# A change to a kernel

A Trainium2 kernel in raw Bass. Each change is traced through the code before it is run; then its result is given, and at the end why.

## The inputs

The reference program's inputs, by name, type and shape:

~~~text
x: float32 [2, 256, 512]
ctx_4096: float32 [2, 512, 512]
L0_attn_Wq: float32 [512, 512]
L0_attn_Wk: float32 [512, 128]
L0_attn_Wv: float32 [512, 128]
L0_attn_Wo: float32 [512, 512]
L0_xattn_Wq: float32 [512, 512]
L0_xattn_bq: float32 [512]
L0_xattn_Wk: float32 [512, 512]
L0_xattn_bk: float32 [512]
L0_ffn_w_gate: float32 [1376, 512]
L0_ffn_w_up: float32 [1376, 512]
L0_ffn_w_down: float32 [512, 1376]
~~~

## The kernel

This version passes the check below. Parts that the changes do not touch are left out, as marked.

~~~python
from contextlib import ExitStack
import numpy as np
import concourse.bass as bass
from concourse import mybir
F32 = mybir.dt.float32
F32R = mybir.dt.float32r
F16 = mybir.dt.float16
BF16 = mybir.dt.bfloat16
ALU = mybir.AluOpType
ACT = mybir.ActivationFunctionType
AX = mybir.AxisListType
P = 128
B, T, D = 2, 256, 512
TT = B * T // P
KD = D // P
HEADS, KV, DH = 32, 8, 16
GROUP = HEADS // KV
NG = B * KV
# ... lines 19 to 23 left out
QK = (HEADS + KV) * DH
QKV = QK + KV * DH
# ... lines 26 to 32 left out
def decoder_layer(nc, x_d, ctx_d, ctxT_d, wqkv_d, wo_d, xwq_d, xwk_d, bq_d, bk_d,
                  gate_d, up_d, down_d, ident_d, mask_d, rope_d, out_d):
    stack = ExitStack()
    with stack:
        def sb(name, shape, dt=F32, where=stack):
            return where.enter_context(nc.sbuf_tensor(name, shape, dt))
        def sb_twice(name, shape, where=stack):
            first = ExitStack()
            plain = sb(name, shape, F32, first)
            first.close()
            return plain, sb(name + "_r", shape, F32R, where)
        def sem(name):
            return stack.enter_context(nc.semaphore(name))
# ... lines 46 to 76 left out
        identb = sb("identb", [P, P], BF16)
        maskb = sb("maskb", [P, P], BF16)
        maskf = sb("maskf", [P, P])
        rope = sb("rope", [P, 2, 2, DH])
# ... lines 81 to 91 left out
        vaug = sb("vaug", [P, TT, KV, 2 * DH])
# ... lines 93 to 101 left out
        mx = sb("mx", [P, 2, 2, 2, 2])
# ... lines 103 to 133 left out
        early = ExitStack()
        qs = sb("qs", [P, B, HEADS // 2, T], F32R, early)
        ks = sb("ks", [P, B, KV, T], F32R, early)
        prob = sb("prob", [P, 2, 6 * T], F32, early)
        early.close()
# ... lines 139 to 143 left out
        late = ExitStack()
        ctxT, ctx_n = [None] * B, [None] * B
        ctxT[0] = sb("ctxT0", [P, KD, CTX], F32, late)
        ctx_n[0] = sb("ctx_n0", [P, PT, D], F32, late)
        ctxT[1], ctxT1_r = sb_twice("ctxT1", [P, KD, CTX], late)
        ctx_n[1], ctx_n1_r = sb_twice("ctx_n1", [P, PT, D], late)
        gT1_hi = sb("gT1_hi", [P, KD, T], F32R, late)
        h_hi = sb("h_hi", [P, KD, B * T], F16, late)
        h_lo = sb("h_lo", [P, KD, B * T], F16, late)
        sb("late_spare", [P, KD * T], F32, late)
        gate_s = sb("gate_s", [P, 2, T], F32, late)
        inter = sb("inter", [P, 2, T], F32, late)
        in_hi = sb("in_hi", [P, 3, T], F16, late)
        in_lo = sb("in_lo", [P, 3, T], F16, late)
        late.close()
        later = ExitStack()
        xprobT_hi = sb("xprobT_hi", [P, 2, PT, P], F32R, later)
        xprobT_lo = sb("xprobT_lo", [P, 2, PT, P], F32R, later)
        later.close()
        sb("shared_places", [P, 60 * 256])
        ctx_tok[1] = sb("ctx_tok1", [P, 2, D])
        gT0 = sb("gT0", [P, KD, T])
        xprob = sb("xprob", [P, 2, CTX])
        xprobT = sb("xprobT", [P, 2, PT, P])
        ps = stack.enter_context(nc.psum_tensor("ps", [P, 8, D], F32))
        x_in = [sem(f"x_in{t}") for t in range(TT)]
        ident_in = sem("ident_in")
        wqkv_in = [sem(f"wqkv_in{k}") for k in range(KD)]
        const_in, xw_in, wo_in, raw_in = (
            sem("const_in"), sem("xw_in"), sem("wo_in"), sem("raw_in"))
        ones_placed, k_low_copied = sem("ones_placed"), sem("k_low_copied")
        k_placed, q_placed = [sem(f"k_placed{b}") for b in range(B)], [
            [sem(f"q_placed{b}{t}") for t in range(2)] for b in range(B)]
        ctxT_in, ctx_in = [sem(f"ctxT_in{b}") for b in range(B)], [sem(f"ctx_in{b}") for b in range(B)]
        m_placed = [sem("m_placed0"), sem("m_placed1")]
        out_stored = sem("out_stored")
        consts_set, bkbc_set, k_zeroed = sem("consts_set"), sem("bkbc_set"), sem("k_zeroed")
        q_zeroed = [sem("q_zeroed0"), sem("q_zeroed1")]
        dot_ready, c_ready, neground_set = sem("dot_ready"), sem("c_ready"), sem("neground_set")
        var_ready, rstd_ready, xn_ready = sem("var_ready"), sem("rstd_ready"), sem("xn_ready")
        shift_ready, xn_act = sem("shift_ready"), sem("xn_act")
        xnT_ps, xnT_high, xnT_low = sem("xnT_ps"), sem("xnT_high"), sem("xnT_low")
        angles_set = sem("angles_set")
        tab_ps, tab_sb, w_high, w_low = sem("tab_ps"), sem("tab_sb"), sem("w_high"), sem("w_low")
        qkv_ps, rope_read, roped_ready = sem("qkv_ps"), sem("rope_read"), sem("roped_ready")
        hi_ready, lo_ready = sem("hi_ready"), sem("lo_ready")
        vT_sb, v_ps, v_sb = sem("vT_sb"), sem("v_ps"), sem("v_sb")
        side_full = [sem(f"side_full{s}") for s in range(4)]
# ... lines 192 to 198 stand in the diff
            sem("abs_done"), sem("inv_ready"), sem("pool_whole"), sem("dve_whole"), sem("tern_ready"))
        tot_ready, dve_step = sem("tot_ready"), sem("dve_step")
        xnb_ready, hT_hi = sem("xnb_ready"), sem("hT_hi")
        gate_ps, up_ps, gate_sb, inter_ready, in_hi_ready, in_lo_ready = (
            sem("gate_ps"), sem("up_ps"), sem("gate_sb"), sem("inter_ready"),
            sem("in_hi_ready"), sem("in_lo_ready"))
        down_ps, out_ready = sem("down_ps"), sem("out_ready")
        def bank(n, width=D):
            return ps[:, n, 0:width]
        PAIR_BANK = (4, 6, 4)
        def packed(kind, w):
            if kind == 0:
                halves = w[:, 0:2 * P].rearrange("p (t c) -> p t c", t=2)
                return [halves[:, :, 0:64].rearrange("p t (d g) -> p t d g", g=KV), halves[:, :, 64:P]]
            return [w[:, at:at + P].rearrange("p (z e m) -> p z e m", z=2, m=8)
                    for at in (2 * P * kind, 2 * P * kind + P)]
        def loaded(kind, w):
            if kind == 0:
                return [w[:, D:QK].rearrange("p (g t d) -> p t d g", g=KV, t=2),
                        w[:, QK:QKV].rearrange("p (t c) -> p t c", t=2)]
            return [w[:, 0:D].rearrange("p (m z a t e) -> p a t z e m", z=2, a=2, t=2, e=8)[:, kind - 1, t]
                    for t in range(2)]
        def slots(g):
            first = 8 * (g % 2) + 2 * (g // 2)
            return slice(first, first + 2)
# ... lines 224 to 285 left out
        def column(piece):
            bank_of = 2 if piece == ("sum", 2) else 0
            return ps[:, bank_of, T:T + 1]
        def column_no(piece):
            return [COLUMN_AT[n] for n in COLUMNS].index(piece) + 1
        def beside(it, slot):
            return BESIDE[it][slot]
# ... lines 293 to 302 left out
        take_banks([p for it in range(NG) for slot in range(3) for p in beside(it, slot)] + beside(NG, 0), (0,))
        take_banks(beside(NG, 1) + beside(NG, 2) + [p for it in range(NG + 1, NG + 4) for slot in range(3)
                                                    for p in beside(it, slot)], (2, 3, 0))
        take_banks(AFTER, (1, 0))
        def side_bank(*piece):
            return ps[:, SIDE_BANKS[side_at[piece][0]], :]
# ... lines 309 to 324 left out
        def whole(eng, unit, w, c):
# ... lines 326 to 328 left out
            rows, at, n = chunks(w)[c]
            v = raw[0:rows, at:at + n]
            unit.tensor_scalar(v, v, inv[0:rows, w:w + 1], ROUND, ALU.mult, ALU.add
# ... lines 332 to 334 left out
        def _(sp):
# ... lines 336 to 349 left out
            for z in range(2):
                sp.dma_start(ks[64 * z + 6:64 * z + 7, :, :, :].bitcast(F32), ones[0:B * KV * T // P, :]
                             ).then_inc(ones_placed, 16)
            def scatter_k(b):
                for high, copies in ((True, (0, 2)), (False, (1,))):
# ... lines 355 to 357 left out
                    for c in copies:
                        for o in range(2):
                            src = (roped_hi if high else roped_lo)[:, 0, o, b * T:(b + 1) * T]
                            sp.dma_start(ks[2 * c + o:P:8, b, :, :].bitcast(F32), src.bitcast(F32)
                                         ).then_inc(k_placed[b], 16)
            def scatter_q(pair, b, o):
                if o == 0 and pair == 1:
                    sp.wait_ge(q_zeroed[b], 1)
                for high, copies in ((True, (0, 1)), (False, (2,))):
                    sp.wait_ge(hi_ready if high else lo_ready, 2 * pair + o + (1 if high else 0))
                    src = (roped_hi if high else roped_lo)[:, pair % 2, o, b * T:(b + 1) * T]
                    for c in copies:
                        sp.dma_start(qs[2 * c + o:P:8, b, 8 * (pair - 1):8 * pair, :].bitcast(F32), src.bitcast(F32)
# ... lines 371 to 381 left out
            def place_maxima(i):
                b, g = group(i)
                sp.wait_ge(m_sb, i + 1)
                for z in range(2):
                    sp.dma_start(qs[64 * z + 6:64 * z + 7, b, slots(g), :].bitcast(F32),
                                 mT[GROUP * z:GROUP * z + GROUP, i % 2, :].bitcast(F32)
                                 ).then_inc(m_placed[i % 2], 16)
            for i in range(NG):
# ... lines 390 to 397 left out
                if i == CTX_LOAD:
                    sp.wait_ge(sT_ps, KV)
# ... lines 400 to 415 left out
            sp.wait_ge(sT_ps, NG)
# ... lines 417 to 423 left out
        def _(pool):
            nc.gpsimd.memset(neghalf[:, :], -0.5).then_inc(consts_set, 1)
            nc.gpsimd.memset(ones[:, :], 1.0).then_inc(consts_set, 1)
            nc.gpsimd.memset(vaug[:, :, :, DH:2 * DH], 1.0).then_inc(consts_set, 1)
# ... lines 428 to 436 left out
            nc.gpsimd.memset(qs[:, 1, :, :].rearrange("p s q -> p (s q)").bitcast(F32), 0.0).then_inc(q_zeroed[1], 1)
# ... lines 438 to 440 left out
            for c in range(2):
                for z in range(2):
                    nc.gpsimd.tensor_copy(angles[:, c, :, z, :, :], rope[:, :, c, 8 * c:8 * c + 8].unsqueeze(
                        3).broadcast_to([P, 2, 8, 8])).then_inc(angles_set, 1)
            root(2)
            root(3)
            for n in range(3 * KD):
                kind, k = divmod(n, KD)
                pool.wait_ge(w_high, n + 1)
                low = wqkv_lo0[:, :] if k == 0 else wqkv_lo1[:, k - 1, :]
                for to, w, high in zip(packed(kind, low), loaded(kind, wqkv[:, k, :]), packed(kind, wqkv_hi[:, k, :])):
                    ins = nc.gpsimd.tensor_tensor(to, w, high.bitcast(F32), ALU.subtract)
                ins.then_inc(w_low, 1)
            pool.wait_ge(const_in, 16 * 4)
            pool.wait_ge(ident_in, 16)
            nc.gpsimd.tensor_copy(identb[:, :], ident[:, :]).then_inc(bkbc_set, 1)
            nc.gpsimd.tensor_copy(maskb[:, :], maskf[:, :]).then_inc(bkbc_set, 1)
            nc.gpsimd.tensor_copy(bqbc[:, :, :], bqk[:, 0, :].unsqueeze(2).broadcast_to([P, KD, 32])
                                  ).then_inc(bkbc_set, 1)
            nc.gpsimd.tensor_copy(bkbc[:, :, :], bqk[:, 1, :].unsqueeze(2).broadcast_to([P, KD, P])
                                  ).then_inc(bkbc_set, 1)
            def side(pieces):
                for piece in pieces:
                    if piece[0] == "whole":
                        whole(pool, nc.gpsimd, *piece[1:])
                    if piece[0] in ("wo", "xo"):
                        root(norm_no(1 if piece[0] == "wo" else 2, piece[1]))
# ... lines 468 to 475 stand in the diff
                        nc.gpsimd.affine_select(out=v, in_=v, compare_op=ALU.is_ge, fill=0.0, base=0,
                                                pattern=[[0, GROUP], [1, P]],
                                                channel_multiplier=-1).then_inc(causal_done, 1)
                side(beside(it, 0) + beside(it, 1) + beside(it, 2))
            side(AFTER)
        @block.scalar
        def _(act):
            act.dma_start(rope[:, :, :, :], rope_d).then_inc(const_in, 16)
            act.dma_start(maskf[:, :], mask_d).then_inc(const_in, 16)
            act.dma_start(bqk[:, 0, :], bq_d).then_inc(const_in, 16)
            act.dma_start(bqk[:, 1, :], bk_d).then_inc(const_in, 16)
            def tile_T(t):
                act.wait_ge(xnT_ps, t + 1)
                nc.scalar.copy(xnT_hi[:, :, t * P:(t + 1) * P],
                               bank(t).rearrange("p (k q) -> p k q", k=KD)).then_inc(xnT_high, 1)
            def normalise(t):
                act.wait_ge(shift_ready, t - 1)
                act.wait_ge(xnT_ps, t - 1)
                nc.scalar.activation(xn[:, t % 2, :], x[:, t, :], ACT.Identity, bias=shift[:, t:t + 1],
                                     scale=rstd[:, t:t + 1]).then_inc(xn_act, 1)
            def high_weights(kind, k):
                if kind == 0:
                    act.wait_ge(wqkv_in[k], 16)
                for to, w in zip(packed(kind, wqkv_hi[:, k, :]), loaded(kind, wqkv[:, k, :])):
                    ins = nc.scalar.copy(to, w)
# ... lines 501 to 511 left out
            def sum_abs(w, c):
                rows, at, n = chunks(w)[c]
                if c == 0:
                    act.wait_ge(raw_in, 16 * [KD, 2 * KD, 1 + 3 * KD][w])
                nc.scalar.activation(tern_target(w)[0:rows, at:at + n], raw[0:rows, at:at + n], ACT.Abs,
                                     accum_out=part[0:rows, w, c:c + 1]).then_inc(abs_done, 1)
            def ternary(w, c):
                rows, at, n = chunks(w)[c]
# ... lines 520 to 522 left out
                nc.scalar.activation(tern_target(w)[0:rows, at:at + n], raw[0:rows, at:at + n], ACT.Sign,
                                     bias=neground[0:rows, :]).then_inc(tern_ready, 1)
            def xattn_prob(t):
# ... lines 526 to 528 left out
                nc.scalar.activation(xprob[:, t % 2, :], side_bank("xs", t), ACT.Exp, bias=xnb[:, t:t + 1],
                                     scale=D ** -0.5, accum_out=xsum[:, t:t + 1]).then_inc(side_done("xs", t), 1)
            def ffn_gate(n):
# ... lines 532 to 536 left out
                nc.scalar.mul(gate_s[0:r, n % 2, :], ps[0:r, 0 + n % 2, 0:T], INTER_SCALE).then_inc(gate_sb, 1)
# ... lines 538 to 543 left out
            def side(pieces):
# ... lines 545 to 617 left out
            nc.scalar.mul(qs[:, 0, :, :].rearrange("p s q -> p (s q)"),
                          ones[:, 0:1].broadcast_to([P, HEADS // 2 * T]), 0.0).then_inc(q_zeroed[0], 1)
# ... lines 620 to 631 left out
            act.wait_ge(tab_ps, 1)
            nc.scalar.copy(tab[:, :, :], bank(2).rearrange("p (c q) -> p c q", c=2)).then_inc(tab_sb, 1)
            act.wait_ge(qkv_ps, 2)
            nc.scalar.copy(vT[64:P, :, :], ps[64:P, 4:6, :]).then_inc(vT_sb, 1)
            for k in range(KD):
                high_weights(2, k)
            high_keys()
            act.wait_ge(lo_ready, 1)
            nc.scalar.copy(roped_lo[64:P, 0, :, :], roped_lo[0:64, 0, :, :].bitcast(F32)).then_inc(k_low_copied, 1)
            act.wait_ge(v_ps, 1)
            nc.scalar.copy(vaug[:, :, :, 0:DH], bank(3).rearrange("p (t g d) -> p t g d", t=TT, g=KV)
                           ).then_inc(v_sb, 1)
            high_roped(1, 0)
            high_roped(1, 1)
            act.wait_ge(qkv_ps, 6)
            raw_k = raw[:, 0:KD * INNER].rearrange("p (k n) -> p k n", k=KD)
            for k in range(KD):
                act.dma_start(raw_k[:, k, :], gate_d[k * P:(k + 1) * P, :]).then_inc(raw_in, 16)
            side(BEFORE[0:1])
            high_roped(2, 0)
            side(BEFORE[1:2])
            high_roped(2, 1)
            for it in range(NG + 4):
                side(beside(it, 0))
                i = it - 2
                if 0 <= i < NG:
# ... lines 658 to 666 stand in the diff
                if 0 <= i < NG:
                    act.wait_ge(pv_ps, i + 1)
                    if i >= 2:
                        act.wait_ge(oT_ps, i - 1)
                    nc.scalar.copy(oT[:, i % 2, :], bank(7, T)).then_inc(pv_sb, 1)
                side(beside(it, 2))
            side(AFTER)
        @block.vector
        def _(dve):
            steps = [0]
            def link(ins):
                steps[0] += 1
                ins.then_inc(dve_step, 1)
                dve.wait_ge(dve_step, steps[0])
            def tile_of(n):
                return n if n < TT else 2 * ((n - TT) // 4) + n % 2
            def stats(n):
                s = n % 4
                link(nc.vector.bn_stats(stat[:, n % 2, :], x[:, tile_of(n), :]))
                link(nc.vector.bn_aggr(mv[:, s, :], stat[:, n % 2, :]))
                if n >= TT:
                    dve.wait_ge(rstd_ready, n - 1)
                nc.vector.tensor_scalar(veps[:, s:s + 1], mv[:, s, 1:2], EPS, None, ALU.add).then_inc(var_ready, 1)
            def normalise(n, transposed):
                s = n % 4
                dve.wait_ge(rstd_ready, n + 1)
# ... lines 693 to 695 left out
            def low_tile(t):
                dve.wait_ge(xnT_high, t + 1)
                cols = slice(t * P, (t + 1) * P)
                nc.vector.tensor_tensor(xnT_lo[:, :, cols], bank(t).rearrange("p (k q) -> p k q", k=KD),
                                        xnT_hi[:, :, cols].bitcast(F32), ALU.subtract).then_inc(xnT_low, 1)
            def rotate(pair):
                rows = 64 if pair == 0 else P
                s = pair % 2
                first = PAIR_BANK[pair]
                src = ps[0:rows, first:first + 2, :].rearrange("p o (b q) -> p (o b) q", b=B)
# ... lines 706 to 710 left out
                cos, sin = turned[0:rows, s, :, :], turned_sin[0:rows, :, :]
                for c, to in ((0, cos), (1, sin)):
                    nc.vector.tensor_tensor(to.rearrange("p o (b q) -> p (o b) q", b=B), src,
                                            tab[0:rows, c, :].unsqueeze(1).broadcast_to([rows, 2 * B, T]),
# ... lines 715 to 732 left out
            nc.vector.memset(ks[:, :, :, :].rearrange("p b g q -> p (b g q)").bitcast(F32), 0.0).then_inc(k_zeroed, 1)
# ... lines 734 to 755 left out
            link(nc.vector.tensor_reduce(fold[:, :], ident[:, :].rearrange("p (j r) -> p r j", r=32), AX.X, ALU.add))
# ... lines 757 to 762 left out
            def sum_parts(w):
                dve.wait_ge(abs_done, CH[w + 1])
                nc.vector.tensor_reduce(tot[:, w:w + 1], part[:, w, :], AX.X, ALU.add).then_inc(tot_ready, 1)
# ... lines 766 to 787 left out
            def x_bias(t):
                c = slice(t, t + 1)
                wait_side(dve, "xs", t)
                link(nc.vector.tensor_reduce(xmx[:, c], side_bank("xs", t), AX.X, ALU.max))
# ... lines 792 to 809 left out
            def ffn(n):
                if n < B * IT:
# ... lines 812 to 817 left out
                    nc.vector.tensor_tensor(inter[0:r, n % 2, :], gate_s[0:r, n % 2, :], ps[0:r, 2 + n % 2, 0:T],
# ... lines 819 to 822 left out
                if n > 1 and n % IT == 1:
                    b = n // IT - 1
                    for q in range(2):
                        t = 2 * b + q
                        dve.wait_ge(down_ps, 2 * IT * b + 2 * IT - 1 + q)
                        nc.vector.scalar_tensor_tensor(out=x[:, t, :], in0=bank(4 + q), scalar=out_scale[:, 1:2],
# ... lines 829 to 860 left out
            def side(pieces):
                for piece in pieces:
                    kind, arg = piece[0], piece[1:]
                    if kind == "low":
                        name, k = arg
                        dve.wait_ge(split_hi, SPLITS.index(arg) + 1)
                        whole_chunk = split[name][0][:, k, :]
                        nc.vector.tensor_tensor(low_part(name)[:, k, :], whole_chunk,
                                                split[name][1][:, k, :].bitcast(F32), ALU.subtract
                                                ).then_inc(split_lo, 1)
                    elif piece in EVACUATED:
                        low_parts(piece)
                    elif kind == "c":
                        wait_side(dve, *piece)
                        row = crow[:, :, :]
                        nc.vector.tensor_tensor(row, side_bank(*piece)[:, 0:KD * 32].rearrange("p (k r) -> p k r", k=KD),
                                                fold[:, :].unsqueeze(1).broadcast_to([P, KD, 32]),
                                                ALU.mult).then_inc(side_done(*piece), 1)
                        wait_side_read(dve, *piece)
                        nc.vector.tensor_reduce(cvec[:, 0:KD], row, AX.X, ALU.add).then_inc(c_ready, 1)
                    elif kind == "part":
                        sum_parts(*arg)
                    elif kind == "whole":
                        whole(dve, nc.vector, *arg)
                    elif kind == "wo":
                        add_self(*arg)
                    elif kind == "n2":
                        cross_input(*arg)
                    elif kind == "xs":
                        x_bias(*arg)
                    elif kind == "xo":
                        add_cross(*arg)
                    elif kind == "n3":
                        normalise(norm_no(2, arg[0]), lambda: before(2, arg[0]))
                    elif kind == "hl":
                        h_low(arg[0])
                    elif kind == "ffn":
# ... lines 898 to 914 stand in the diff
                    dve.wait_ge(oT_ps, i + 1)
                    o = ps[:, 7, T:2 * T].rearrange("p (q h e) -> p q h e", q=2, h=GROUP)
                    link(nc.vector.reciprocal(rden[:, i % 2, :, :], o[:, :, :, DH]))
                    for q in range(2):
                        nc.vector.tensor_tensor(
                            ctx_tok[b][:, q, 4 * DH * g:4 * DH * (g + 1)].rearrange("p (h d) -> p h d", d=DH),
# ... lines 921 to 926 stand in the diff
                i = it
                if i < NG:
                    dve.wait_ge(mT_ps, i + 1)
                    if i >= 2:
                        dve.wait_ge(m_placed[i % 2], 32 * (i // 2))
                    nc.vector.tensor_scalar(mT[:, i % 2, :], ps[0:2 * GROUP, 0, 0:P], -1.0, None, ALU.mult
                                            ).then_inc(m_sb, 1)
            side(AFTER)
        @block.tensor
        def _(pe):
            def transpose_tile(to, src):
                for k in range(KD):
                    mm = nc.tensor.transpose(to[:, k * P:(k + 1) * P], src[:, k * P:(k + 1) * P], ident[:, :])
                return mm
            def tile_T(t):
                if t < 2:
                    pe.wait_ge(xn_ready, t + 1)
                else:
                    pe.wait_ge(xn_act, t - 1)
                transpose_tile(bank(t), xn[:, t % 2, :]).then_inc(xnT_ps, 1)
            def tables_T():
                pe.wait_ge(angles_set, 4)
                for c in range(2):
                    for q in range(2):
                        at = slice(c * T + q * P, c * T + (q + 1) * P)
                        mm = nc.tensor.transpose(ps[:, 2, at], angles[:, c, q, :, :, :].rearrange(
                            "p z d s -> p (z d s)"), ident[:, :])
                mm.then_inc(tab_ps, 1)
            def keys_high(b):
# ... lines 956 to 958 left out
                for k in range(KD):
                    pe.wait_ge(w_high, k + 1)
                    for o in range(2):
                        for right in (xnT_hi, xnT_lo):
                            nc.tensor.matmul(ps[:, 4 + o, cols], wqkv_hi[:, k, o * P:(o + 1) * P],
                                             right[:, k, cols], start=(k == 0 and right is xnT_hi), stop=False)
            def keys_low(b):
                cols = slice(b * T, (b + 1) * T)
                for k in range(KD):
                    pe.wait_ge(w_low, k + 1)
                    for o in range(2):
                        mm = nc.tensor.matmul(ps[:, 4 + o, cols], low_weights(k)[:, o * P:(o + 1) * P],
                                              xnT_hi[:, k, cols], start=False, stop=(k == KD - 1))
                mm.then_inc(qkv_ps, 1)
            def low_weights(k):
                return wqkv_lo0[:, :] if k == 0 else wqkv_lo1[:, k - 1, :]
            def project(pair):
# ... lines 976 to 978 left out
                for o in range(2):
                    out = bank(PAIR_BANK[pair] + o)
# ... lines 981 to 986 left out
                    for k in range(KD):
                        pe.wait_ge(w_low, KD * pair + k + 1)
                        mm = nc.tensor.matmul(out, low_weights(k)[:, cols], xnT_hi[:, k, :], start=False,
                                              stop=(k == KD - 1))
                    mm.then_inc(qkv_ps, 1)
            def values_T():
                pe.wait_ge(vT_sb, 1)
                for t in range(TT):
                    for half in range(2):
                        mm = nc.tensor.transpose(ps[:, 3, t * P + 64 * half:t * P + 64 * half + 64],
                                                 vT[64:P, half, t * P:(t + 1) * P], ident[64:P, 64:P])
                mm.then_inc(v_ps, 1)
            def three_passes(to, left, left_lo, right, right_lo):
                for k in range(KD):
                    for n, (lhs, rhs) in enumerate(((left, right), (left, right_lo), (left_lo, right))):
                        mm = nc.tensor.matmul(to, lhs(k), rhs(k), start=(k == 0 and n == 0),
                                              stop=(k == KD - 1 and n == 2))
                return mm
            def side_products(pieces):
                for piece in pieces:
# ... lines 1007 to 1014 left out
                    if kind == "a":
                        m, half = arg
                        for k in range(KD):
                            mm = nc.tensor.matmul(to[:, 0:T], xwq[:, k, m * P:(m + 1) * P],
                                                  xwk[:, k, half * T:(half + 1) * T],
                                                  start=(k == 0), stop=(k == KD - 1))
                    elif kind == "u":
                        for k in range(KD):
                            mm = nc.tensor.matmul(to[:, 0:T], bkbc[:, k, :], xwq[:, k, arg[0] * T:(arg[0] + 1) * T],
                                                  start=(k == 0), stop=(k == KD - 1))
                    elif kind == "c":
                        for k in range(KD):
                            for j in range(P // 32):
                                mm = nc.tensor.matmul(
# ... lines 1029 to 1032 left out
                    elif kind == "cc":
                        t = arg[0]
                        pe.wait_ge(norm_done, 2 * KV * (t // 2 + 1))
                        mm = transpose_tile(to, ctx_tok[t // 2][:, t % 2, :])
                    elif kind == "wo":
# ... lines 1038 to 1041 left out
                        if t >= 2:
                            wait_split(pe, "wo")
                            mm = three_passes(to, lambda k: ctx_cols1[0][:, k, cols],
                                              lambda k: ctx_cols1[1][:, k, cols],
                                              lambda k: split["wo"][1][:, k, :], lambda k: low_part("wo")[:, k, :])
                        for k in range(KD if t < 2 else 0):
                            mm = nc.tensor.matmul(to, ctx_cols[:, k, cols], wo[:, k, :],
                                                  start=(k == 0), stop=(k == KD - 1))
                    elif kind == "xT":
                        n = norm_no(*arg)
                        pe.wait_ge(xn_ready, xn_count(n))
                        mm = transpose_tile(to, xn[:, n % 2, :])
                    elif kind == "g":
# ... lines 1055 to 1060 left out
                        for j in range(2):
                            m = 2 * half + j
                            for k in range(KD):
                                mm = nc.tensor.matmul(to[:, j * T:(j + 1) * T], amat[:, k, m * P:(m + 1) * P],
                                                      xnT[:, k, b * T:(b + 1) * T],
                                                      start=(k == 0), stop=(k == KD - 1))
                    elif kind == "xs":
# ... lines 1068 to 1073 left out
                        if b == 1:
                            wait_split(pe, "ctxT")
                            mm = three_passes(to, lambda k: gT1_hi[:, k, cols], lambda k: gT1_lo[:, k, cols],
                                              lambda k: ctxT1_hi[:, k, :], lambda k: low_part("ctxT")[:, k, :])
                        for m in range(KD if b == 0 else 0):
                            mm = nc.tensor.matmul(to, gT0[:, m, cols], ctxT[b][:, m, :],
                                                  start=(m == 0), stop=(m == KD - 1))
                    elif kind == "xpT":
                        t = arg[0]
                        wait_side_read(pe, "xs", t)
                        mm = transpose_tile(to, xprob[:, t % 2, :])
                    elif kind == "xo":
                        t = arg[0]
                        wait_side_read(pe, "xpT", t)
                        pe.wait_ge(ctx_in[t // 2], 16)
                        if t >= 2:
                            wait_split(pe, "ctx")
                            mm = three_passes(to, lambda k: xprobT_hi[:, t % 2, k, :],
                                              lambda k: xprobT_lo[:, t % 2, k, :],
                                              lambda k: ctx1_hi[:, k, :], lambda k: low_part("ctx")[:, k, :])
                        for k in range(PT if t < 2 else 0):
                            mm = nc.tensor.matmul(to, xprobT[:, t % 2, k, :], ctx_n[t // 2][:, k, :],
                                                  start=(k == 0), stop=(k == PT - 1))
                    elif kind == "ffn":
                        n = arg[0]
                        if n < B * IT:
                            ffn_up(n)
                        if n >= 2:
                            ffn_down(n - 2)
                    if piece in side_at:
                        mm.then_inc(side_full[s], 1)
            def ffn_up(n):
                b, it = divmod(n, IT)
                r = inner_rows(it)
                cols = slice(it * P, it * P + r)
                if it == 0:
                    for t in (2 * b, 2 * b + 1):
                        wait_side_read(pe, "xT", 2, t)
                if n == 0:
                    for s in (2, 3):
# ... lines 1114 to 1120 stand in the diff
                    if n >= 2 and where == 2:
                        pe.wait_ge(inter_ready, n - 1)
                    for k in range(KD):
                        for h in (h_hi, h_lo):
                            mm = nc.tensor.matmul(ps[0:r, where + n % 2, 0:T], w[:, k, cols],
                                                  h[:, k, b * T:(b + 1) * T],
                                                  start=(k == 0 and h is h_hi), stop=(k == KD - 1 and h is h_lo))
                    mm.then_inc(ready, 1)
            def ffn_down(n):
                b, it = divmod(n, IT)
                r = inner_rows(it)
                pe.wait_ge(in_lo_ready, n + 1)
                if n == 0:
                    pe.wait_ge(tern_ready, CH[3])
                if n == IT:
                    pe.wait_ge(out_ready, 2)
                for q in range(2):
                    for half in (in_hi, in_lo):
                        mm = nc.tensor.matmul(bank(4 + q), half[0:r, n % 3, q * P:(q + 1) * P],
                                              down_q[0:r, it * D:(it + 1) * D],
                                              start=(it == 0 and half is in_hi),
                                              stop=(it == IT - 1 and half is in_lo))
                    mm.then_inc(down_ps, 1)
            pe.wait_ge(consts_set, 2)
            def keep_busy(n):
                for _ in range(n):
                    nc.tensor.matmul(bank(7, P), ones[:, :], ones[:, :], start=True, stop=True)
            for _ in range(WARM_UP):
                nc.tensor.matmul(bank(7), ones[:, :], ones[:, :].unsqueeze(1).broadcast_to([P, 4, P]),
# ... lines 1150 to 1152 left out
            keep_busy(4)
            tile_T(1)
            keep_busy(4)
            tile_T(2)
            keep_busy(2)
            keys_high(0)
            tile_T(3)
            keys_low(0)
            keys_high(1)
            keys_low(1)
            tables_T()
            project(1)
            values_T()
            project(2)
            pe.wait_ge(rope_read, 4)
            side_products(BEFORE)
            def scores_by_query(i):
                b, g = group(i)
                s = slots(g).start
                if i == 0:
                    pe.wait_ge(tab_sb, 1)
                    pe.wait_ge(v_sb, 1)
                    pe.wait_ge(ones_placed, 16 * 2)
                if i % KV == 0:
                    pe.wait_ge(k_placed[b], 16 * 6)
# ... lines 1178 to 1205 stand in the diff
                nc.tensor.transpose(ps[0:2 * GROUP, 0, 0:P], mx[:, i % 2, :, :, :].rearrange("p z h q -> p (z h q)"),
                                    ident[:, :]).then_inc(mT_ps, 1)
            def column_sum(piece):
                if piece[0] == "dot":
                    pe.wait_ge(dot_ready, 1)
                    terms = dotp[:, :]
                else:
# ... lines 1213 to 1236 stand in the diff
                if i == 0:
                    pe.wait_ge(side_read[1], used_before[1])
                if i >= 1:
                    pe.wait_ge(pv_sb, i)
                    pe.wait_ge(norm_done, 2 * i)
                for h in range(GROUP):
                    j = h % 2 * 2 + h // 2
                    nc.tensor.matmul(ps[32 * h:32 * h + 32, 7, 0:T], vaug[:, 2 * b, g, :],
                                     prob[:, i % 2, j * T:(j + 1) * T], start=True, stop=False,
                                     tile_position=(0, 32 * h))
                for h in range(GROUP):
                    j = h % 2 * 2 + h // 2
                    mm = nc.tensor.matmul(ps[32 * h:32 * h + 32, 7, P:T], vaug[:, 2 * b + 1, g, :],
                                          prob[:, i % 2, 4 * T + j * P:4 * T + (j + 1) * P], start=False,
                                          stop=True, tile_position=(0, 32 * h))
                mm.then_inc(pv_ps, 1)
            def output_T(i):
                pe.wait_ge(pv_sb, i + 1)
                for q in range(2):
                    mm = nc.tensor.transpose(ps[:, 7, T + q * P:T + (q + 1) * P], oT[:, i % 2, q * P:(q + 1) * P],
                                             ident[:, :])
                mm.then_inc(oT_ps, 1)
# ... lines 1259 to 1269 stand in the diff
                if 0 <= it - 3 < NG:
                    weighted_values(it - 3)
                side_products(beside(it, 2))
                if it in COLUMN_AT:
                    pe.wait_ge(max_done, 2 * min(it + 1, NG))
                    column_sum(COLUMN_AT[it])
                if it < NG:
                    if it in COLUMN_AT:
                        pe.wait_ge(column_read, column_no(COLUMN_AT[it]))
                    maxima_T(it)
            pe.wait_ge(norm_done, 2 * NG)
            side_products(AFTER)
def kernel(**inputs):
    import concourse.bacc as _bacc
    from concourse.bass_utils import run_bass_kernel_spmd as _run
    a = {k: np.asarray(v) for k, v in inputs.items()}
    order = [(2 * n + par) * GROUP + h for n in range(KV // 2) for h in range(GROUP) for par in range(2)]
    wq = a["L0_attn_Wq"].reshape(D, HEADS, DH)[:, order].reshape(D, D)
    freq = (1.0 / np.float32(500000.0) ** (np.arange(0, DH, 2, dtype=np.float32) / np.float32(DH))).astype(np.float32)
    angle = (np.arange(T, dtype=np.float32)[:, None] * freq[None]).astype(np.float32)
    cos, sin = np.cos(angle), np.sin(angle)
    table = np.stack([np.concatenate([cos, cos], 1), np.concatenate([-sin, sin], 1)], 1)
    rope = np.ascontiguousarray(table.reshape(2, P, 2, DH).transpose(1, 0, 2, 3).astype(np.float32))
    mask = np.where(np.arange(P)[None, :] > np.arange(P)[:, None], np.float32(MASKED), np.float32(0)).astype(np.float32)
    arrays = {
# ... lines 1295 to 1309 left out
~~~

## The check

Each version is built for the chip and then run in the instruction-level simulator with its race detector on. The run must end, and the outputs must be finite and agree with the reference within bounds. A version can fail by a data race, a semaphore race, a deadlock, NaN or inf, wrong values, a read of memory that it has not written, or a refusal by the build. The simulator fills memory that was never written with NaN and refuses most reads of bytes that still belong to an earlier tile.

## Change 1, to the kernel above

~~~diff
--- before.py
+++ after.py
@@ -192,7 +192,7 @@
         side_read = [sem(f"side_read{s}") for s in range(4)]
         column_ps, column_read = sem("column_ps"), sem("column_read")
         split_hi, split_lo, evacuated_hi = sem("split_hi"), sem("split_lo"), sem("evacuated_hi")
-        low_ps, smax_ps, max_done, mT_ps, m_sb = sem("low_ps"), sem("smax_ps"), sem("max_done"), sem("mT_ps"), sem("m_sb")
+        smax_ps, max_done, mT_ps, m_sb = sem("smax_ps"), sem("max_done"), sem("mT_ps"), sem("m_sb")
         sT_ps, exp_done, causal_done = sem("sT_ps"), sem("exp_done"), sem("causal_done")
         pv_ps, pv_sb, oT_ps, norm_done = sem("pv_ps"), sem("pv_sb"), sem("oT_ps"), sem("norm_done")
         abs_done, inv_ready, pool_whole, dve_whole, tern_ready = (
@@ -468,8 +468,8 @@
             for it in range(NG + 4):
                 i = it - 2
                 if 0 <= i < NG:
-                    for first in (4 * T, 0):
-                        pool.wait_ge(exp_done, 2 * i + (1 if first else 2))
+                    pool.wait_ge(exp_done, i + 1)
+                    for first in (0, 4 * T):
                         width = T if first == 0 else P
                         v = prob[:, i % 2, first:first + GROUP * width].rearrange(
                             "p (h q) -> p h q", h=GROUP)[:, :, 0:P]
@@ -658,9 +658,7 @@
                     act.wait_ge(sT_ps, i + 1)
                     if i >= 2:
                         act.wait_ge(pv_ps, i - 1)
-                    nc.scalar.activation(prob[:, i % 2, 4 * T:6 * T].rearrange("p (z q) -> p z q", z=2),
-                                         ps[:, 2:4, T:2 * T], ACT.Exp, scale=DH ** -0.5).then_inc(exp_done, 1)
-                    nc.scalar.activation(prob[:, i % 2, 0:4 * T], ps[:, 4:6, :].rearrange("p a b -> p (a b)"),
+                    nc.scalar.activation(prob[:, i % 2, :], ps[:, 3:6, :].rearrange("p a b -> p (a b)"),
                                          ACT.Exp, scale=DH ** -0.5).then_inc(exp_done, 1)
                 side(beside(it, 1))
                 i = it - 3
@@ -898,17 +896,6 @@
                         ffn(*arg)
             dve.wait_ge(consts_set, 3)
             for it in range(NG + 4):
-                i = it
-                if i < NG:
-                    dve.wait_ge(low_ps, i + 1)
-                    if i >= 2:
-                        dve.wait_ge(mT_ps, i - 1)
-                    nc.vector.tensor_reduce(mx[:, i % 2, :, :, 0], ps[:, 2:4, 0:T].rearrange(
-                        "p z (h k) -> p z h k", h=2), AX.X, ALU.max).then_inc(max_done, 1)
-                    dve.wait_ge(smax_ps, i + 1)
-                    nc.vector.tensor_reduce(mx[:, i % 2, :, :, 1], ps[:, 0:2, :].rearrange(
-                        "p z (h k) -> p z h k", h=2), AX.X, ALU.max).then_inc(max_done, 1)
-                side(beside(it, 0))
                 i = it - 4
                 if 0 <= i < NG:
                     b, g = group(i)
@@ -921,6 +908,17 @@
                             o[:, q, :, 0:DH],
                             rden[:, i % 2, q, :].unsqueeze(2).broadcast_to([P, GROUP, DH]),
                             ALU.mult).then_inc(norm_done, 1)
+                i = it
+                if i < NG:
+                    dve.wait_ge(smax_ps, i + 1)
+                    if i >= 2:
+                        dve.wait_ge(mT_ps, i - 1)
+                    nc.vector.tensor_reduce(mx[:, i % 2, :, :, 0], bank(2).rearrange("p (z h k) -> p z h k", z=2, h=2),
+                                            AX.X, ALU.max).then_inc(max_done, 1)
+                    nc.vector.tensor_reduce(mx[:, i % 2, :, :, 1],
+                                            ps[:, 0:2, :].rearrange("p z (h k) -> p z h k", h=2),
+                                            AX.X, ALU.max).then_inc(max_done, 1)
+                side(beside(it, 0))
                 side(beside(it, 1) + beside(it, 2))
                 if it in COLUMN_AT:
                     take_column(COLUMN_AT[it])
@@ -1114,7 +1112,7 @@
                         pe.wait_ge(side_read[s], used[s])
                     pe.wait_ge(column_read, len(COLUMNS))
                     pe.wait_ge(tern_ready, CH[2])
-                    pe.wait_ge(exp_done, 2 * NG)
+                    pe.wait_ge(exp_done, NG)
                 if n >= 2:
                     pe.wait_ge(gate_sb, n - 1)
                 for w, where, ready in ((gate_q, 0, gate_ps), (up_q, 2, up_ps)):
@@ -1178,28 +1176,30 @@
                 if i % 4 == 0:
                     pe.wait_ge(q_placed[b][g % 2], 16 * 6)
                 if i >= 1:
-                    pe.wait_ge(max_done, 2 * i - 1)
-                if i >= 3:
-                    pe.wait_ge(exp_done, 2 * (i - 3) + 1)
-                tri = maskb[:, :].unsqueeze(1).broadcast_to([P, 2, P])
+                    pe.wait_ge(max_done, 2 * i)
+                tri = maskb[:, :].unsqueeze(1)
                 rows = [slice(64 * z, 64 * z + 64) for z in range(2)]
-                for z in range(2):
-                    nc.tensor.matmul(ps[:, 2 + z, 0:T].rearrange("p (h k) -> p h k", h=2), identb[:, :], tri,
-                                     start=True, stop=False, skip_group_check=True)
+                def mask_late(z):
+                    nc.tensor.matmul(bank(z).rearrange("p (h k) -> p h k", h=2)[:, :, P:2 * P], identb[:, :],
+                                     tri.broadcast_to([P, 2, P]), start=True, stop=False, skip_group_check=True)
+                def early(z, h):
+                    return nc.tensor.matmul(ps[:, 2, (2 * z + h) * P:(2 * z + h + 1) * P], qs[rows[z], b, s + h, 0:P],
+                                            ks[rows[z], b, g, 0:P], start=False, stop=True, skip_group_check=True)
+                def late(z, h):
+                    nc.tensor.matmul(ps[:, z, h * T:(h + 1) * T], qs[rows[z], b, s + h, P:T],
+                                     ks[rows[z], b, g, :], start=False, stop=True, skip_group_check=True)
+                nc.tensor.matmul(bank(2).rearrange("p (h k) -> p h k", h=4), identb[:, :],
+                                 tri.broadcast_to([P, 4, P]), start=True, stop=False, skip_group_check=True)
+                mask_late(1)
                 for h in range(2):
-                    for z in range(2):
-                        mm = nc.tensor.matmul(ps[:, 2 + z, h * P:(h + 1) * P], qs[rows[z], b, s + h, 0:P],
-                                              ks[rows[z], b, g, 0:P], start=False, stop=True, skip_group_check=True)
-                mm.then_inc(low_ps, 1)
+                    early(0, h)
+                    late(1, h)
                 if i >= 1:
                     pe.wait_ge(m_sb, i)
-                for z in range(2):
-                    nc.tensor.matmul(bank(z).rearrange("p (h k) -> p h k", h=2)[:, :, P:2 * P], identb[:, :], tri,
-                                     start=True, stop=False, skip_group_check=True)
+                mask_late(0)
                 for h in range(2):
-                    for z in range(2):
-                        mm = nc.tensor.matmul(ps[:, z, h * T:(h + 1) * T], qs[rows[z], b, s + h, P:T],
-                                              ks[rows[z], b, g, :], start=False, stop=True, skip_group_check=True)
+                    late(0, h)
+                    mm = early(1, h)
                 mm.then_inc(smax_ps, 1)
             def maxima_T(i):
                 pe.wait_ge(max_done, 2 * (i + 1))
@@ -1213,24 +1213,26 @@
                     pe.wait_ge(tot_ready, piece[1] + 1)
                     terms = tot[:, piece[1]:piece[1] + 1]
                     if piece == ("sum", 2):
-                        pe.wait_ge(exp_done, 2 * NG)
+                        pe.wait_ge(max_done, 2 * NG)
                 nc.tensor.matmul(column(piece), ones[:, :], terms, start=True, stop=True).then_inc(column_ps, 1)
             def scores_by_key(i):
                 b, g = group(i)
                 pe.wait_ge(m_placed[i % 2], 32 * (i // 2 + 1))
                 if i >= 1:
-                    pe.wait_ge(exp_done, 2 * i)
+                    pe.wait_ge(exp_done, i)
                 else:
                     pe.wait_ge(rope_read, 6)
                 rows = [slice(64 * z, 64 * z + 64) for z in range(2)]
-                for z in range(2):
-                    nc.tensor.matmul(bank(4 + z), ks[rows[z], b, g, 0:P], qs[rows[z], b, slots(g), :],
+                def early(z):
+                    nc.tensor.matmul(bank(3 + z), ks[rows[z], b, g, 0:P], qs[rows[z], b, slots(g), :],
                                      start=True, stop=True)
-                pe.wait_ge(max_done, 2 * min(i + 3, NG) - 1)
-                for z in range(2):
-                    mm = nc.tensor.matmul(ps[:, 2 + z, T:2 * T], ks[rows[z], b, g, P:T],
-                                          qs[rows[z], b, slots(g), P:T], start=True, stop=True)
-                mm.then_inc(sT_ps, 1)
+                def late(z):
+                    return nc.tensor.matmul(ps[:, 5, z * T:(z + 1) * T], ks[rows[z], b, g, P:T],
+                                            qs[rows[z], b, slots(g), P:T], start=True, stop=True)
+                early(0)
+                late(1)
+                early(1)
+                late(0).then_inc(sT_ps, 1)
             def weighted_values(i):
                 b, g = group(i)
                 pe.wait_ge(causal_done, 2 * (i + 1))
@@ -1259,11 +1261,11 @@
             pe.wait_ge(bkbc_set, 4)
             pe.wait_ge(consts_set, 3)
             for it in range(NG + 4):
+                if 0 <= it - 4 < NG:
+                    output_T(it - 4)
                 if it < NG:
                     scores_by_query(it)
                 side_products(beside(it, 0))
-                if 0 <= it - 4 < NG:
-                    output_T(it - 4)
                 if 0 <= it - 2 < NG:
                     scores_by_key(it - 2)
                 side_products(beside(it, 1))
~~~

### Trace

1. Hunks in order.
   - `low_ps` is dropped.
   - Pool waits `exp_done, i + 1` once, then runs two selects on `prob`.
   - ACT runs one exp over `ps[:, 3:6, :]` into `prob[:, i % 2, :]`.
   - DVE puts the norm for it-4 first, then two reduces (bank 2, banks 0-1), then side slot 0.
   - `ffn_up` waits `exp_done, NG`.
   - `scores_by_query` uses bank 2 for four early blocks and banks 0-1 for the late ones.
   - `column_sum` waits `max_done, 2 * NG`.
   - `scores_by_key` uses banks 3, 4 and 5.
   - `output_T(it - 4)` moves to the head of the PE loop.

2. `low_ps`: its increment and its wait both go. No printed line uses the name afterwards. Whether a left-out line does cannot be seen.

3. Exp layout. T=256, so three banks hold 1536 fp32, which is 6T, and `prob` is `[P, 2, 6 * T]`. `early(z)` writes bank 3+z: 2 slots by 256 queries, 512 columns, landing at `prob` 0:4T. `late(z)` writes bank 5 at `z * T:(z + 1) * T`: 2 slots by 128, landing at 4T:6T. `weighted_values` reads `j * T` and `4 * T + j * P` with j = 2z + slot, which agrees. The free size of 1536 is below the 4K the Trainium skill gives ScalarE for PSUM (ScalarE: Activation LUTs).

4. Is every count of `exp_done` rescaled? One increment now occurs per group. Pool: i=0 waits 1, i=15 waits 16. PE key scores: i=1 waits 1, i=15 waits 15. `ffn_up` waits NG=16, the final total. Each is reachable and exact. Pool's two selects still give 2 of `causal_done`, and `pe.wait_ge(causal_done, 2 * (i + 1))` still fits. The select order does not matter, since both come after the whole exp and cover disjoint columns.

5. Query scores, i=0. Bank 2: the mask matmul with start=True covers all 4 x 128 columns, then `early(z, h)` adds at `(2 * z + h) * P`. `mask_late(1)` starts bank 1 on columns 128:256 and 384:512. `late(1, h)` adds there and overwrites columns 0:128 and 256:384, whose bits the start cleared. Bank 0 behaves the same after `mask_late(0)`. No further start=True hits a bank while its group is open. Early queries 0:P get keys 0:P with the triangle; late queries get keys 0:T with the triangle on P:2P. Both are right.

6. Maxima. Bank 2 viewed as `(z h k)` with z=2, h=2 gives `mx[..., z, h, 0]`, matching the write offset. Banks 0-1 give q=1. Both come after `smax_ps, i + 1`, incremented by `early(1, 1)`, the last matmul. Matmuls complete in program order by the Trainium skill (TensorE: Matmul & The Clock Gate), so `early(0, h)` and all late ones are covered. Reuse of `mx[i % 2]` waits `mT_ps, i - 1`, the transpose of group i-2.

7. Bank reuse by the query path. At i=5 PE waits `max_done, 10`, all ten reduces of groups 0-4, before touching banks 2 and 1. Could `mask_late(1)`, now issued ahead of `m_sb`, meet the mT read? That read is `ps[0:2 * GROUP, 0, 0:P]`, bank 0 only, and `mask_late(0)` stays behind `pe.wait_ge(m_sb, i)`. Columns in bank 0 are read before `maxima_T` through `column_read`. Closed.

8. Initial contents. Bank 2 held the tables; i=0 waits `tab_sb`. Bank 3 held V; i=0 waits `v_sb`. Banks 4-5 held pair 2; key score 0 waits `rope_read, 6`. Later key scores wait `exp_done, i`, which frees banks 3, 4 and 5 together.

9. Do two row tiles write one bank at the same time? z=0 contracts rows 0-63 and z=1 rows 64-127, and the Trainium skill (PSUM page) warns that simultaneous writes from different row tiles into one bank x quadrant collide.
   - Bank 2: `early(0, 1)` and `early(1, 0)` are separated by `late(1, 1)` and the full-height `mask_late(0)`, which needs all rows of the array. The neighbours within each run alternate banks: 2, 1, 2, 1, then 0, 2, 0, 2.
   - Bank 5: the order is early(0) bank 3, late(1) bank 5, early(1) bank 4, late(0) bank 5. early(1) uses the same row tile as late(1), so it starts streaming behind it. Starts are in program order, so late(0) begins no sooner than early(1).
   - The margin here is thinner than for bank 2, only the drain of late(1), but that drain leads late(0)'s by at least its 256 columns' stream. This is the tightest spot.

10. Does late(0)'s start=True in bank 5 damage late(1)? It clears bits, not data, and late(1) is a complete single-matmul group. Nothing accumulates there afterwards.

11. Deadlock trace, it=6. PE `output_T(2)` waits `pv_sb, 3`. ACT gives that at it=5 from weighted values 2, issued by PE at it=5. ACT's wait at that point, `oT_ps, 1`, was met by `output_T(0)` at it=4. DVE at it=6 waits `oT_ps, 3`, given at the PE loop's head, then normalises, then waits `smax_ps, 7` from the next PE block. `weighted_values(3)` waits `norm_done, 6`, groups 0-2, given at DVE's head. `scores_by_query(6)` waits `max_done, 12` and `m_sb, 6`, both from DVE it=5. No cycle in the printed waits.

12. Ends. At it=0..3 there is no norm. At it=16..19 there are no query scores, and `output_T(12..15)` runs at the head with matching DVE norms. The final `norm_done, 32` is reached. Side pieces of slot 0 on DVE now follow the norm and the maxima, whose producers PE issues before that slot's products.

13. Bank 7. `output_T` writes columns T:2T after `pv_sb, i + 1`, so ACT's read is over. DVE reads them, and the next weighted values wait for `norm_done`. Moving `output_T` earlier crosses only query scores in banks 0-2 and side slot 0. Side use of bank 7 is fenced by `side_read[1]` before the first weighted values.

14. Column ("sum", 2) is in bank 2 at T. The key scores no longer use bank 2, so `max_done, 2 * NG` covers its last readers. `ffn_up` later waits for all of `column_read` before writing bank 2, and for `exp_done, NG` before bank 3. The exact `SIDE_BANKS` values are left out. The final piece banks could not have been 2 or 3 while the old exp read them up to group 15, and banks 4-5 were busy in both versions.

15. `qs` row 6 is overwritten by `place_maxima` after `m_sb, i + 1`, which follows every query matmul of group i through `smax_ps`, `max_done` and `mT_ps`. The key scores wait on `m_placed`. Still ordered.

16. Weighing: counts, layouts and bank fences all close. The riskiest new access is `late(0)` in bank 5 shortly after `late(1)`, closed by `early(1)` standing between them on late(1)'s row tile. Left-out waits on `exp_done` or `low_ps` are the remaining doubt. The forecast is that the version passes.

Verdict before the run: it passes the check (chance of passing: 82 in 100).

### Result

The version failed with a data race.

~~~text
PsumBankConflict: PSUM bank conflict (core 0): PE WRITE(ps) and the earlier PE WRITE(ps) both use PSUM bank 2, partitions 0-31, and nothing orders them: the earlier instruction is PE instruction #150 and engine PE is only synchronized with PE instructions through #113. PSUM collision: two Tensor Engine matmuls from different row tiles (stationary operands at SBUF partitions 0 and 64, tiling mode 64x128) write the same PSUM bank quadrant (partitions 0-127 and 0-127) without ordering. The PE array runs different row tiles of one tiling mode concurrently; on trn2 this is NRT error 1004 (PSUM_COLLISION) at 4 or more fp32 columns per matmul and silently wrong sums at 1-2 columns.
Prior Instruction I-1740 :  PE Matmult out=[dt.float32@ps_set+1152:[[4096, 128], [1, 128]]] in=[dt.float32r@ks_set:[[4096, 64], [1, 128]], dt.float32r@qs_set+256:[[8192, 64], [1, 128]]] start_tensor_calc=False stop_tensor_calc=True tile_size=(64, 128) tile_position=(0, 0) 
Current Instruction I-1744 :  PE Matmult out=[dt.float32@ps_set+1280:[[4096, 128], [1, 128]]] in=[dt.float32r@ks_set+262144:[[4096, 64], [1, 128]], dt.float32r@qs_set+524288:[[8192, 64], [1, 128]]] start_tensor_calc=False stop_tensor_calc=True tile_size=(64, 128) tile_position=(64, 0) 
~~~

## Trying a fix

Instruction I-1740 writes element 1152 = 2 * 512 + 128 at tile position (0, 0): `early(0, 1)`. I-1744 writes 1280 = 2 * 512 + 256 at (64, 0): `early(1, 0)`. Both write bank 2 of one group. `m_sb` does not report this group's `early(0, 1)`, and PE is synchronized only through #113. The change caused this by packing both z into bank 2; before it, each z had its own bank. Step 9 saw the hazard but took `mask_late(0)` and alternating banks for ordering. Bank 5 repeats it: `late(1)`, then `late(0)`, with only `early(1)` between. A completion wait must separate the row tiles in both banks. Keeping the packed banks keeps the single exp, so PE waits on its own increments: `low_ps` and a second semaphore.

~~~diff
--- before.py
+++ after.py
@@ -193,4 +193,5 @@
         column_ps, column_read = sem("column_ps"), sem("column_read")
         split_hi, split_lo, evacuated_hi = sem("split_hi"), sem("split_lo"), sem("evacuated_hi")
+        low_ps, late_ps = sem("low_ps"), sem("late_ps")
         smax_ps, max_done, mT_ps, m_sb = sem("smax_ps"), sem("max_done"), sem("mT_ps"), sem("m_sb")
         sT_ps, exp_done, causal_done = sem("sT_ps"), sem("exp_done"), sem("causal_done")
@@ -1193,9 +1194,11 @@
                 mask_late(1)
                 for h in range(2):
-                    early(0, h)
                     late(1, h)
+                    mm = early(0, h)
+                mm.then_inc(low_ps, 1)
                 if i >= 1:
                     pe.wait_ge(m_sb, i)
                 mask_late(0)
+                pe.wait_ge(low_ps, i + 1)
                 for h in range(2):
                     late(0, h)
@@ -1231,6 +1234,7 @@
                                             qs[rows[z], b, slots(g), P:T], start=True, stop=True)
                 early(0)
-                late(1)
+                late(1).then_inc(late_ps, 1)
                 early(1)
+                pe.wait_ge(late_ps, i + 1)
                 late(0).then_inc(sT_ps, 1)
             def weighted_values(i):
~~~

`low_ps` reaches i + 1 when `early(0, 1)` completes, before either z=1 write to bank 2; the second semaphore does the same between `late(1)` and `late(0)`. Each wait counts only increments already issued by PE, so neither can deadlock, and later increments follow the wait. Across groups, `max_done` and `exp_done` fence the banks. Swapping `late(1, h)` with `early(0, h)` keeps both behind their masks. The remaining risk is a second fault in left-out side pieces. Chance of passing: 87 in 100.

The patched version passed the check.

The patched version passed, so the added waits satisfy the check and its waits end. They cure the fault: a completion wait now parts the row tiles in both banks, and the single exp stays. The wait on `low_ps` also holds back `late(0, 0)`, which writes bank 0, and the rule does not ask for that. Bank 5's wait and the swapped query order were not run alone, and the patched version was not run on a chip.

## Why change 1 failed

The rule is in the message and on the PSUM page of the Trainium skill: different row tiles may not access one bank at the same time, and software must synchronise them. What protected these lines before the change was the bank choice, `2 + z`, `z` and `4 + z`, so no bank took both row tiles within a group.

On the chip such an overlap gives error 1004 or wrong sums, by both sources. Whether this pair overlaps there is not shown, since the full-height `mask_late(0)` stands between; bank 5 has no such matmul, and its failure was not run.

The trace in hindsight. Step 9 went wrong. It asked the right question and cited the collision rule, then closed it by position in the stream: the bank 2 pair is "separated by `late(1, 1)` and the full-height `mask_late(0)`", and in bank 5 "late(0) begins no sooner than early(1)". It assumed that neighbours and in-order starts count as ordering. The one wait printed between the bank 2 pair, `pe.wait_ge(m_sb, i)`, is absent at i=0 and otherwise reaches back only to the previous group's maxima. The bank 5 margin was a timing estimate without support: `early(1)` runs on the other row tile than `late(0)`, so nothing holds `late(0)` until `late(1)` has finished. The alternation "0, 2, 0, 2" is read rightly, but it orders nothing. Step 16 repeats the false closure. Step 14 closed the final piece banks partly by inference from the old version, though it owned that `SIDE_BANKS` is left out.

To carry over. When a change packs products of one tiling mode whose stationary operands start at different row partitions (here 0 and 64) into one PSUM bank on a shared 32-partition quadrant, look for a semaphore wait, direct or through another engine, or an explicit drain, that covers the first row tile's completion before the second row tile writes. Intervening matmuls and in-order issue do not satisfy this check.
